# DLRM forward pass with embedding lookup, pairwise dots and top MLP

A Trainium2 kernel in raw Bass, and a series of changes to it. Each change is traced through the code, then its result is given.

The kernel scores 512 samples in four tiles of 128. Seven tables are looked up by one-hot matmuls over the whole batch, the other nineteen by indirect gathers into `emb`, which the tensor engine transposes in six groups per tile through the two `bank_xt` banks; the vector engine copies even groups into `XT` and the scalar engine odd ones. For each sample a 27 by 27 gram matrix goes to `bank_gram`, the vector engine spreads its distinct pairs into `pairs`, and these are transposed through `bank_z` into `zT` for the first layer. The later layers use `bank_z` and `bank_h2`, the biases and Relu are split between the scalar and vector engines, and the results collect in `y_row`. Every dependency between engines is a hand-written semaphore count, such as `transposed`, `xt_ready`, `gram_spread` or `y_ready`.

## The inputs

The reference program's inputs, by name, type and shape:

~~~text
r_dense_features: float32 [512, 128]
ids: int32 [512, 26]
tbl_0: float32 [12500, 128]
tbl_1: float32 [12500, 128]
tbl_2: float32 [1250, 128]
tbl_3: float32 [12500, 128]
tbl_4: float32 [12500, 128]
tbl_5: float32 [125000, 128]
tbl_6: float32 [1000, 128]
tbl_7: float32 [1000, 128]
tbl_8: float32 [1000, 128]
tbl_9: float32 [12500, 128]
tbl_10: float32 [12500, 128]
tbl_11: float32 [1250, 128]
tbl_12: float32 [1000, 128]
tbl_13: float32 [1000, 128]
tbl_14: float32 [12500, 128]
tbl_15: float32 [1250, 128]
tbl_16: float32 [12500, 128]
tbl_17: float32 [12500, 128]
tbl_18: float32 [1250, 128]
tbl_19: float32 [1000, 128]
tbl_20: float32 [1000, 128]
tbl_21: float32 [1000, 128]
tbl_22: float32 [1000, 128]
tbl_23: float32 [1000, 128]
tbl_24: float32 [1000, 128]
tbl_25: float32 [1000, 128]
W_top1: float32 [607, 512]
b_top1: float32 [512]
W_top2: float32 [512, 256]
b_top2: float32 [256]
W_top3: float32 [256, 1]
~~~

## The kernel

This version passes the check below.

~~~python
import concourse.bass as bass
from concourse import mybir
from contextlib import ExitStack
P = 128
NF = 26
D = 128
BATCH = 512
TILES = BATCH // P
SLOTS = NF + 1
ROWS = 32
QUADS = 4
HALF = (SLOTS - 1) // 2
Z_CHUNKS = 3
Z_RUNS = SLOTS // Z_CHUNKS
Z_ROWS = Z_RUNS * HALF
WRAP = SLOTS + HALF
H1, H2 = 512, 256
M1, M2 = H1 // P, H2 // P
PICKED = list(range(19, 26))
GATHERED = [f for f in range(NF) if f not in PICKED]
OH_TABLES = len(PICKED)
G_TABLES = len(GATHERED)
DENSE_SLOT = G_TABLES
OH_SLOT = G_TABLES + 1
VOCAB = 1000
CH = 8
VP = VOCAB // CH
DVE_CH = 6
ACT_CH = CH - DVE_CH
RING = 3
GROUPS = [(0, 4), (4, 8), (8, 12), (12, 15), (15, 18), (18, 20)]
NG = len(GROUPS)
assert GROUPS[-1][1] == OH_SLOT
def dlrm_tower(nc, dense, ids_p, ids_t, tables, w1_pairs, w1_dense, b1, w2, b2, w3, out):
    f32, f32r, i32, u32 = mybir.dt.float32, mybir.dt.float32r, mybir.dt.int32, mybir.dt.uint32
    ALU, ACT = mybir.AluOpType, mybir.ActivationFunctionType
    with ExitStack() as ctx:
        def sb(name, shape, dt=f32):
            return ctx.enter_context(nc.sbuf_tensor(name, shape, dt))
        def bank(name, cols=512):
            return ctx.enter_context(nc.psum_tensor(name, [P, cols], f32))
        def sem(name):
            return ctx.enter_context(nc.semaphore(name))
        def sems(name, n):
            return [sem(f"{name}{i}") for i in range(n)]
        ident = sb("ident", [P, P])
        row_id = sb("row_id", [P, CH])
        neg_row_id = sb("neg_row_id", [P, CH])
        ids_sb = sb("ids_sb", [P, TILES, NF], i32)
        ids_bc = sb("ids_bc", [P, RING, BATCH], i32)
        tab = sb("tab", [P, RING, CH, D])
        tab_hi = sb("tab_hi", [P, RING, CH, D], f32r)
        tab_lo = sb("tab_lo", [P, RING, CH, D], f32r)
        onehot = sb("onehot", [P, RING, CH, BATCH], f32r)
        distance = sb("distance", [P, RING, ACT_CH, BATCH])
        pickedT = sb("pickedT", [P, OH_TABLES, BATCH])
        emb = sb("emb", [P, 2, OH_SLOT, D])
        XT = sb("XT", [P, P, SLOTS])
        denseT = sb("denseT", [P, P])
        Zd = sb("Zd", [P, ROWS * (WRAP + 1)])
        pairs = sb("pairs", [P, SLOTS * HALF])
        zT = sb("zT", [P, Z_CHUNKS, P])
        w1_sb = sb("w1_sb", [P, Z_CHUNKS, H1])
        w1d_sb = sb("w1d_sb", [P, 2, H1])
        w1s_sb = sb("w1s_sb", [P, H1])
        w2_sb = sb("w2_sb", [P, M1, H2])
        w3_sb = sb("w3_sb", [P, M2])
        b1_sb = sb("b1_sb", [P, M1])
        b2_sb = sb("b2_sb", [P, M2])
        h1T = sb("h1T", [P, M1, P])
        h2T = sb("h2T", [P, M2, P])
        y_row = sb("y_row", [1, BATCH])
        bank_xt = [bank("bank_xt0"), bank("bank_xt1")]
        bank_gram = bank("bank_gram", 1024)
        bank_z = bank("bank_z")
        bank_h1 = [bank("bank_h1a"), bank("bank_h1b")]
        bank_h2 = bank("bank_h2")
        ids_loaded = sem("ids_loaded")
        ids_bc_loaded = sems("ids_bc_loaded", OH_TABLES)
        tab_loaded = sems("tab_loaded", OH_TABLES)
        w1d_loaded = sem("w1d_loaded")
        weights_loaded = sem("weights_loaded")
        dense_loaded = sems("dense_loaded", TILES)
        gathered = [sems(f"gathered{a}_", NG) for a in range(2)]
        zeroed = sem("zeroed")
        consts_ready = sem("consts_ready")
        neg_ready = sem("neg_ready")
        pad_zeroed = sem("pad_zeroed")
        picked_laid_0 = sem("picked_laid_0")
        w1s_ready = sem("w1s_ready")
        ids_spread = sem("ids_spread")
        hi_ready = sem("hi_ready")
        lo_ready = sem("lo_ready")
        dve_onehot = sem("dve_onehot")
        act_distance = sem("act_distance")
        act_onehot = sem("act_onehot")
        picked = sem("picked")
        picked_out = sem("picked_out")
        picked_laid = sem("picked_laid")
        transposed = sem("transposed")
        xt_ready = [sem("xt_ready0"), sem("xt_ready1")]
        gram_ready = sem("gram_ready")
        gram_spread = sem("gram_spread")
        pairs_ready = sem("pairs_ready")
        z_ready = sem("z_ready")
        zT_ready = sem("zT_ready")
        h1_sum = sem("h1_sum")
        h1_act = sem("h1_act")
        h1_dve = sem("h1_dve")
        h2_sum = sem("h2_sum")
        h2_act = sem("h2_act")
        h2_dve = sem("h2_dve")
        y_sum = sem("y_sum")
        y_ready = sem("y_ready")
        stored = sem("stored")
        g_dmas = [min(hi, G_TABLES) - lo for lo, hi in GROUPS]
        def wait_ring(eng, k):
            if k >= RING:
                eng.wait_ge(picked, k - RING + 1)
        block = ctx.enter_context(nc.Block())
        @block.sync
        def _(sp):
            def load_dense(t):
                sp.dma_start(emb[:, t % 2, DENSE_SLOT, :], dense[t * P:(t + 1) * P, :]).then_inc(dense_loaded[t], 16)
            def load_ids_bc(k):
                f = PICKED[k]
                sp.dma_start(ids_bc[0:VP, k % RING, :], ids_t[f:f + 1, :].to_broadcast((VP, BATCH))).then_inc(ids_bc_loaded[k], 16)
            def load_table(k):
                sp.dma_start(tab[0:VP, k % RING, :, :],
                             tables[PICKED[k]].rearrange("(p c) d -> p c d", c=CH)).then_inc(tab_loaded[k], 16)
            sp.dma_start(ids_sb[:, :, :], ids_p).then_inc(ids_loaded, 16)
            load_table(0)
            load_ids_bc(1)
            load_ids_bc(2)
            load_table(1)
            load_dense(0)
            load_table(2)
            for k in range(3, OH_TABLES):
                sp.wait_ge(act_onehot, k - RING + 1)
                sp.wait_ge(dve_onehot, 2 * (k - RING + 1))
                load_ids_bc(k)
                sp.wait_ge(lo_ready, k - RING + 1)
                load_table(k)
            load_dense(1)
            sp.wait_ge(picked, 2)
            sp.dma_start(w1d_sb[:, :, :], w1_dense.rearrange("(a p) h -> p a h", p=P)).then_inc(w1d_loaded, 16)
            sp.dma_start(w1_sb[0:Z_ROWS, :, :], w1_pairs.rearrange("(q k) h -> k q h", k=Z_ROWS)).then_inc(weights_loaded, 16)
            sp.dma_start(w2_sb[:, :, :], w2.rearrange("(k p) h -> p k h", p=P)).then_inc(weights_loaded, 16)
            sp.dma_start(b1_sb[:, :], b1).then_inc(weights_loaded, 16)
            sp.dma_start(b2_sb[:, :], b2).then_inc(weights_loaded, 16)
            sp.dma_start(w3_sb[:, :], w3).then_inc(weights_loaded, 16)
            for t in range(2, TILES):
                sp.wait_ge(transposed, (t - 1) * NG)
                load_dense(t)
            sp.wait_ge(y_ready, TILES)
            sp.dma_start(out.rearrange("b o -> o b"), y_row[:, :]).then_inc(stored, 16)
            sp.wait_ge(stored, 16)
        @block.gpsimd
        def _(pool):
            pool.iota(row_id[:, :], pattern=[[1, CH]], base=0, channel_multiplier=CH,
                      allow_small_or_imprecise_dtypes=True).then_inc(consts_ready, 1)
            pool.memset(ident[:, :], 0.0).then_inc(zeroed, 1)
            pool.wait_ge(zeroed, 1)
            pool.affine_select(out=ident[:, :], in_=ident[:, :], compare_op=ALU.not_equal, fill=1.0,
                               base=0, pattern=[[-1, P]], channel_multiplier=1).then_inc(consts_ready, 1)
            pool.wait_ge(ids_loaded, 16)
            for t in range(TILES):
                for g, (lo, hi) in enumerate(GROUPS):
                    if t >= 2:
                        pool.wait_ge(transposed, (t - 2) * NG + g + 1)
                    for slot in range(lo, min(hi, G_TABLES)):
                        f = GATHERED[slot]
                        pool.indirect_dma_start(
                            out=emb[:, t % 2, slot, :], out_offset=None, in_=tables[f][:, :],
                            in_offset=bass.IndirectOffsetOnAxis(ap=ids_sb[:, t, f:f + 1].bitcast(u32), axis=0),
                        ).then_inc(gathered[t % 2][g], 16)
        @block.tensor
        def _(pe):
            def pick_rows(k):
                if k >= 2:
                    pe.wait_ge(picked_out, k - 1)
                for n, part in enumerate((tab_hi, tab_lo)):
                    pe.wait_ge((hi_ready, lo_ready)[n], k + 1)
                    for c in range(CH):
                        if n == 0 and c == 0:
                            pe.wait_ge(dve_onehot, 2 * k + 1)
                        if n == 0 and c == DVE_CH // 2:
                            pe.wait_ge(dve_onehot, 2 * k + 2)
                        if n == 0 and c == DVE_CH:
                            pe.wait_ge(act_onehot, k + 1)
                        last = nc.tensor.matmul(bank_h1[k % 2][:, :], part[0:VP, k % RING, c, :],
                                                onehot[0:VP, k % RING, c, :],
                                                start=(n == 0 and c == 0), stop=(n == 1 and c == CH - 1))
                last.then_inc(picked, 1)
            def transpose_group(t, g):
                lo, hi = GROUPS[g]
                n = t * NG + g
                pe.wait_ge(gathered[t % 2][g], (t // 2 + 1) * 16 * g_dmas[g])
                if g == NG - 1:
                    pe.wait_ge(dense_loaded[t], 16)
                if n >= 2:
                    pe.wait_ge(xt_ready[g % 2], n // 2)
                for slot in range(lo, hi):
                    last = nc.tensor.transpose(bank_xt[g % 2][:, (slot - lo) * P:(slot - lo + 1) * P],
                                               emb[:, t % 2, slot, :], ident[:, :])
                last.then_inc(transposed, 1)
            def tile(t):
                more = t + 1 < TILES
                pe.wait_ge(xt_ready[0], (t + 1) * (NG // 2))
                pe.wait_ge(xt_ready[1], (t + 1) * (NG // 2))
                pe.wait_ge(picked_laid, t + 1)
                if t:
                    pe.wait_ge(gram_spread, t)
                else:
                    pe.wait_ge(picked_laid_0, 1)
                for i in range(P // QUADS):
                    for s in range(QUADS):
                        b = s * ROWS + i
                        last = nc.tensor.matmul(bank_gram[s * ROWS:s * ROWS + SLOTS, i * ROWS:i * ROWS + SLOTS],
                                                XT[:, b, :], XT[:, b, :], start=True, stop=True)
                last.then_inc(gram_ready, 1)
                pe.wait_ge(w1s_ready, 1)
                if t:
                    pe.wait_ge(h1_act, t)
                    pe.wait_ge(h1_dve, t)
                else:
                    pe.wait_ge(picked_out, OH_TABLES)
                sums = [bank_h1[m // 2][:, (m % 2) * P:(m % 2 + 1) * P] for m in range(M1)]
                for m in range(M1):
                    nc.tensor.matmul(sums[m], w1s_sb[:, m * P:(m + 1) * P], denseT[:, :],
                                     start=(m % 2 == 0), stop=False, skip_group_check=True)
                if more:
                    transpose_group(t + 1, 0)
                    transpose_group(t + 1, 1)
                pe.wait_ge(pairs_ready, t + 1)
                if t:
                    pe.wait_ge(h2_act, t)
                for q in range(Z_CHUNKS):
                    last = nc.tensor.transpose(bank_z[0:Z_ROWS, q * P:(q + 1) * P],
                                               pairs[:, q * Z_ROWS:(q + 1) * Z_ROWS], ident[:, :])
                last.then_inc(z_ready, 1)
                if more:
                    transpose_group(t + 1, 2)
                    transpose_group(t + 1, 3)
                pe.wait_ge(zT_ready, t + 1)
                pe.wait_ge(weights_loaded, 16 * 5)
                for m in range(M1):
                    for q in range(Z_CHUNKS):
                        last = nc.tensor.matmul(sums[m], w1_sb[0:Z_ROWS, q, m * P:(m + 1) * P], zT[0:Z_ROWS, q, :],
                                                start=False, stop=(q == Z_CHUNKS - 1), skip_group_check=True)
                    if m % 2:
                        last.then_inc(h1_sum, 1)
                if t:
                    pe.wait_ge(h2_dve, t)
                    pe.wait_ge(y_ready, t)
                for half in range(2):
                    pe.wait_ge((h1_act, h1_dve)[half], t + 1)
                    for m in range(M2):
                        for k in range(2 * half, 2 * half + 2):
                            last = nc.tensor.matmul((bank_z, bank_h2)[m][:, 0:P], w2_sb[:, k, m * P:(m + 1) * P],
                                                    h1T[:, k, :], start=(k == 0), stop=(k == M1 - 1))
                        if half:
                            last.then_inc(h2_sum, 1)
                if more:
                    transpose_group(t + 1, 4)
                    transpose_group(t + 1, 5)
                pe.wait_ge(h2_act, t + 1)
                pe.wait_ge(h2_dve, t + 1)
                for k in range(M2):
                    last = nc.tensor.matmul(bank_h2[0:1, 2 * P:3 * P], w3_sb[:, k:k + 1], h2T[:, k, :],
                                            start=(k == 0), stop=(k == M2 - 1))
                last.then_inc(y_sum, 1)
            pe.wait_ge(consts_ready, 2)
            after = {1: (0,), 2: (1,), 3: (2, 3), 4: (4, 5)}
            for k in range(OH_TABLES):
                pick_rows(k)
                for g in after.get(k, ()):
                    transpose_group(0, g)
            for t in range(TILES):
                tile(t)
        @block.vector
        def _(dve):
            def compare(k):
                dve.wait_ge(ids_spread, k + 1)
                wait_ring(dve, k)
                n = DVE_CH // 2
                ids = bank_gram[0:VP, (k % 2) * BATCH:(k % 2 + 1) * BATCH].rearrange("p (a b) -> p a b", a=1)
                for c in (0, n):
                    rows = row_id[0:VP, c:c + n].rearrange("p (c a) -> p c a", a=1)
                    nc.vector.tensor_tensor(onehot[0:VP, k % RING, c:c + n, :], ids.to_broadcast((VP, n, BATCH)),
                                            rows.to_broadcast((VP, n, BATCH)), ALU.is_equal).then_inc(dve_onehot, 1)
            def take_lo(k):
                dve.wait_ge(hi_ready, k + 1)
                nc.vector.tensor_tensor(tab_lo[0:VP, k % RING, :, :], tab[0:VP, k % RING, :, :],
                                        tab_hi[0:VP, k % RING, :, :].bitcast(f32), ALU.subtract).then_inc(lo_ready, 1)
            def lay_group(t, g):
                lo, hi = GROUPS[g]
                dve.wait_ge(transposed, t * NG + g + 1)
                nc.vector.tensor_copy(XT[:, :, lo:hi].rearrange("p b s -> p s b"),
                                      bank_xt[0][:, 0:(hi - lo) * P].rearrange("p (s b) -> p s b", b=P)
                                      ).then_inc(xt_ready[0], 1)
            def tile(t):
                more = t + 1 < TILES
                dve.wait_ge(gram_ready, t + 1)
                gram = bank_gram[:, :].rearrange("p (i c) -> p c i", c=ROWS)
                zd = Zd[:, 0:ROWS * WRAP].rearrange("p (r c) -> p c r", c=WRAP)
                nc.vector.transpose(zd[:, 0:SLOTS, :], gram[:, 0:SLOTS, :])
                nc.vector.transpose(zd[:, SLOTS:WRAP, :], gram[:, 0:HALF, :]).then_inc(gram_spread, 1)
                dve.wait_ge(gram_spread, t + 1)
                if t:
                    dve.wait_ge(z_ready, t)
                nc.vector.tensor_copy(pairs[:, :].rearrange("p (j s) -> p j s", s=HALF),
                                      Zd[:, :].rearrange("p (r c) -> p r c", c=WRAP + 1)[:, 0:SLOTS, 1:1 + HALF]
                                      ).then_inc(pairs_ready, 1)
                if more:
                    lay_group(t + 1, 0)
                    lay_group(t + 1, 2)
                dve.wait_ge(h1_sum, t * 2 + 2)
                for m in range(M1 // 2, M1):
                    last = nc.vector.tensor_scalar(h1T[:, m, :], bank_h1[1][:, (m % 2) * P:(m % 2 + 1) * P],
                                                   b1_sb[:, m:m + 1], 0.0, ALU.add, ALU.max)
                last.then_inc(h1_dve, 1)
                dve.wait_ge(h2_sum, t * 2 + 2)
                nc.vector.tensor_scalar(h2T[:, 1, :], bank_h2[:, 0:P], b2_sb[:, 1:2], 0.0,
                                        ALU.add, ALU.max).then_inc(h2_dve, 1)
                if more:
                    lay_group(t + 1, 4)
            nc.vector.memset(bank_gram[:, :], 0.0).then_inc(pad_zeroed, 1)
            dve.wait_ge(consts_ready, 1)
            after = {2: 0, 4: 2, 5: 4}
            for k in range(OH_TABLES):
                compare(k)
                take_lo(k)
                if k in after:
                    lay_group(0, after[k])
            dve.wait_ge(w1d_loaded, 16)
            nc.vector.tensor_tensor(w1s_sb[:, :], w1d_sb[:, 0, :], w1d_sb[:, 1, :], ALU.add).then_inc(w1s_ready, 1)
            dve.wait_ge(weights_loaded, 16 * 5)
            for t in range(TILES):
                tile(t)
        @block.scalar
        def _(act):
            def spread_ids(k):
                act.wait_ge(ids_bc_loaded[k], 16)
                if k >= 2:
                    act.wait_ge(dve_onehot, 2 * (k - 1))
                nc.scalar.copy(bank_gram[0:VP, (k % 2) * BATCH:(k % 2 + 1) * BATCH],
                               ids_bc[0:VP, k % RING, :]).then_inc(ids_spread, 1)
            def take_hi(k):
                act.wait_ge(tab_loaded[k], 16)
                wait_ring(act, k)
                nc.scalar.copy(tab_hi[0:VP, k % RING, :, :], tab[0:VP, k % RING, :, :]).then_inc(hi_ready, 1)
            def compare(k):
                for c in range(ACT_CH):
                    nc.scalar.activation(distance[0:VP, k % RING, c, :], ids_bc[0:VP, k % RING, :], ACT.Square,
                                         bias=neg_row_id[0:VP, DVE_CH + c:DVE_CH + c + 1]).then_inc(act_distance, 1)
                act.wait_ge(act_distance, (k + 1) * ACT_CH)
                nc.scalar.activation(onehot[0:VP, k % RING, DVE_CH:CH, :], distance[0:VP, k % RING, :, :], ACT.Relu,
                                     bias=1.0, scale=-1.0).then_inc(act_onehot, 1)
            def take_picked(k):
                act.wait_ge(picked, k + 1)
                nc.scalar.copy(pickedT[:, k, :], bank_h1[k % 2][:, :]).then_inc(picked_out, 1)
            def lay_picked(t, tables, src, done):
                if t:
                    act.wait_ge(gram_ready, t)
                nc.scalar.copy(XT[:, :, OH_SLOT + tables[0]:OH_SLOT + tables[1]].rearrange("p b s -> p s b"),
                               src).then_inc(done, 1)
            def lay_picked_tile(t):
                act.wait_ge(picked_out, OH_TABLES)
                lay_picked(t, (0, OH_TABLES), pickedT[:, :, t * P:(t + 1) * P], picked_laid)
            def lay_group(t, g):
                lo, hi = GROUPS[g]
                act.wait_ge(transposed, t * NG + g + 1)
                if g == NG - 1:
                    nc.scalar.copy(denseT[:, :], bank_xt[1][:, (DENSE_SLOT - lo) * P:(DENSE_SLOT - lo + 1) * P])
                nc.scalar.copy(XT[:, :, lo:hi].rearrange("p b s -> p s b"),
                               bank_xt[1][:, 0:(hi - lo) * P].rearrange("p (s b) -> p s b", b=P)
                               ).then_inc(xt_ready[1], 1)
            def tile(t):
                more = t + 1 < TILES
                if more:
                    lay_picked_tile(t + 1)
                    lay_group(t + 1, 1)
                act.wait_ge(z_ready, t + 1)
                nc.scalar.copy(zT[0:Z_ROWS, :, :].rearrange("p q b -> p (q b)"),
                               bank_z[0:Z_ROWS, 0:Z_CHUNKS * P]).then_inc(zT_ready, 1)
                if more:
                    lay_group(t + 1, 3)
                act.wait_ge(h1_sum, t * 2 + 1)
                for m in range(M1 // 2):
                    last = nc.scalar.activation(h1T[:, m, :], bank_h1[0][:, m * P:(m + 1) * P], ACT.Relu,
                                                bias=b1_sb[:, m:m + 1])
                last.then_inc(h1_act, 1)
                act.wait_ge(h2_sum, t * 2 + 1)
                nc.scalar.activation(h2T[:, 0, :], bank_z[:, 0:P], ACT.Relu, bias=b2_sb[:, 0:1]).then_inc(h2_act, 1)
                if more:
                    lay_group(t + 1, 5)
                act.wait_ge(y_sum, t + 1)
                nc.scalar.copy(y_row[:, t * P:(t + 1) * P], bank_h2[0:1, 2 * P:3 * P]).then_inc(y_ready, 1)
            act.dma_start(ids_bc[0:VP, 0, :], ids_t[PICKED[0]:PICKED[0] + 1, :].to_broadcast((VP, BATCH))
                          ).then_inc(ids_bc_loaded[0], 16)
            act.wait_ge(consts_ready, 1)
            nc.scalar.mul(neg_row_id[:, :], row_id[:, :], -1.0).then_inc(neg_ready, 1)
            act.wait_ge(neg_ready, 1)
            act.wait_ge(pad_zeroed, 1)
            spread_ids(0)
            after = {4: 1, 5: 3, 6: 5}
            for k in range(OH_TABLES):
                if k + 1 < OH_TABLES:
                    spread_ids(k + 1)
                take_hi(k)
                compare(k)
                if k:
                    take_picked(k - 1)
                if k in after:
                    lay_group(0, after[k])
            last = OH_TABLES - 1
            act.wait_ge(picked_out, last)
            lay_picked(0, (0, last), pickedT[:, 0:last, 0:P], picked_laid_0)
            act.wait_ge(picked, OH_TABLES)
            lay_picked(0, (last, last + 1), bank_h1[last % 2][:, 0:P].rearrange("p (s b) -> p s b", s=1), picked_laid)
            take_picked(last)
            act.wait_ge(weights_loaded, 16 * 5)
            for t in range(TILES):
                tile(t)
def pair_rows():
    feature = [1 + f for f in GATHERED] + [0] + [1 + f for f in PICKED]
    order = []
    for j in range(SLOTS):
        for step in range(1, HALF + 1):
            a, b = sorted((feature[j], feature[(j + step) % SLOTS]))
            order.append(D + a * (2 * SLOTS - a - 1) // 2 + (b - a - 1))
    return order
def kernel(**inputs):
    import numpy as np
    import concourse.bacc as bacc
    from concourse import mybir as mb
    from concourse.bass_utils import run_bass_kernel_spmd
    ids = np.asarray(inputs["ids"])
    w1 = np.asarray(inputs["W_top1"])
    n_pairs = SLOTS * HALF
    laid = {
        "dense": np.asarray(inputs["r_dense_features"]),
        "ids_p": ids.reshape(TILES, P, NF).transpose(1, 0, 2),
        "ids_t": ids.transpose(),
        "w1_pairs": w1[np.array(pair_rows())],
        "w1_dense": np.concatenate([w1[0:D], w1[D + n_pairs:]]),
        "b1": np.asarray(inputs["b_top1"]).reshape(M1, P).transpose(),
        "w2": np.asarray(inputs["W_top2"]),
        "b2": np.asarray(inputs["b_top2"]).reshape(M2, P).transpose(),
        "w3": np.asarray(inputs["W_top3"]).reshape(M2, P).transpose(),
    }
    for f in range(NF):
        laid[f"tbl_{f}"] = np.asarray(inputs[f"tbl_{f}"])
    nc = bacc.Bacc("TRN2", target_bir_lowering=False, num_devices=1)
    arrays, args = {}, {}
    for name, a in laid.items():
        a = np.ascontiguousarray(a)
        arrays[f"in_{name}"] = a
        args[name] = nc.dram_tensor(f"in_{name}", a.shape, mb.dt.from_np(a.dtype), kind="ExternalInput").ap()
    out = nc.dram_tensor("out_y", (BATCH, 1), mb.dt.float32, kind="ExternalOutput").ap()
    tables = [args.pop(f"tbl_{f}") for f in range(NF)]
    dlrm_tower(nc, tables=tables, out=out, **args)
    result = run_bass_kernel_spmd(nc, [arrays], core_ids=[0])
    return result.results[0]["out_y"]
~~~

## The check

Each version is built for the chip and then run in the instruction-level simulator with its race detector on. The run must end, and the outputs must be finite and agree with the reference within bounds. A version can fail by a data race (a PSUM bank conflict among them), a semaphore race, a deadlock, NaN or inf, wrong values, a read of memory that it has not written, or a refusal by the build. The simulator fills memory that was never written with NaN and refuses most reads of bytes that still belong to an earlier tile.

## Change 1, to the kernel above

This one passes the check and is taken as given; a later change starts from it.

~~~diff
--- before.py
+++ after.py
@@ -204,6 +204,13 @@
                     last = nc.tensor.transpose(bank_xt[g % 2][:, (slot - lo) * P:(slot - lo + 1) * P],
                                                emb[:, t % 2, slot, :], ident[:, :])
                 last.then_inc(transposed, 1)
+            def keep_warm(n):
+                for _ in range(n):
+                    nc.tensor.transpose(bank_xt[0][:, 0:P], ident[:, :], ident[:, :])
+            def turn_pairs(t, q):
+                pe.wait_ge(pairs_ready, t * Z_CHUNKS + q + 1)
+                nc.tensor.transpose(bank_z[0:Z_ROWS, q * P:(q + 1) * P],
+                                    pairs[:, q * Z_ROWS:(q + 1) * Z_ROWS], ident[:, :]).then_inc(z_ready, 1)
             def tile(t):
                 more = t + 1 < TILES
                 pe.wait_ge(xt_ready[0], (t + 1) * (NG // 2))
~~~

## Change 2, to the kernel above

~~~diff
--- before.py
+++ after.py
@@ -230,8 +230,8 @@
                     nc.tensor.matmul(sums[m], w1s_sb[:, m * P:(m + 1) * P], denseT[:, :],
                                      start=(m % 2 == 0), stop=False, skip_group_check=True)
                 if more:
-                    transpose_group(t + 1, 0)
-                    transpose_group(t + 1, 1)
+                    for g in range(3):
+                        transpose_group(t + 1, g)
                 pe.wait_ge(pairs_ready, t + 1)
                 if t:
                     pe.wait_ge(h2_act, t)
@@ -240,7 +240,6 @@
                                                pairs[:, q * Z_ROWS:(q + 1) * Z_ROWS], ident[:, :])
                 last.then_inc(z_ready, 1)
                 if more:
-                    transpose_group(t + 1, 2)
                     transpose_group(t + 1, 3)
                 pe.wait_ge(zT_ready, t + 1)
                 pe.wait_ge(weights_loaded, 16 * 5)
@@ -250,6 +249,8 @@
                                                 start=False, stop=(q == Z_CHUNKS - 1), skip_group_check=True)
                     if m % 2:
                         last.then_inc(h1_sum, 1)
+                if more:
+                    transpose_group(t + 1, 4)
                 if t:
                     pe.wait_ge(h2_dve, t)
                     pe.wait_ge(y_ready, t)
~~~

The change moves the next tile's `transpose_group(t + 1, 2)` ahead of the `pairs_ready` wait and adds a `transpose_group(t + 1, 4)` call after the `h1_sum` matmuls. Two things are to be checked: whether the `xt_ready[0]` wait of group 2 can be met at its new place, and whether each count of `transposed` still stands for the group that `lay_group` waits for.

With t = 0, group 2 has n = 8 and waits for `xt_ready[0]` at 4. Tile 0 gave three raises. The fourth is `lay_group(1, 0)`, which the vector engine issues after a `pairs` copy that needs only `gram_ready` and `gram_spread`, so this wait is met.

`transposed` stands at 6 when `tile(0)` begins. Groups 0 to 3 bring 10, the added group 4 brings 11, and the unchanged calls for groups 4 and 5 behind the second layer bring 12 and 13. `lay_group(1, 4)` waits for 6 + 4 + 1 = 11, which the added call gives, and follows the vector engine's wait for `h2_sum` at 2. After raising that count the tensor engine goes on to the second group 4, whose wait, `xt_ready[0]` at 10 // 2 = 5, was met by `lay_group(1, 2)`. It therefore writes `bank_xt[0]` while the vector engine copies from it.

`lay_group(1, 5)` also waits for 12, the repeat of group 4. The tensor engine rewrites group 4 before it reaches group 5, so the conflict on `bank_xt[0]` is met first.

Verdict: it fails with a data race.

Result: the version failed with a data race.

~~~text
PsumBankConflict: PSUM bank conflict (core 0): DVE READ(bank_xt0) and the earlier PE WRITE(bank_xt0) both use PSUM bank 0, partitions 0-31, and nothing orders them: the earlier instruction is PE instruction #308 and engine DVE is only synchronized with PE instructions through #305. Two engines may not access one 2048-byte PSUM bank within the same 32-partition quadrant at the same time, reads included and whether or not their bytes overlap (here partitions 0-127 on PE and 0-127 on DVE): the bank is one single-ported RAM per partition and the hardware does not arbitrate. On trn2 the NEFF runs to completion and NRT reports TRAINIUM_NC_ERROR_TYPE_PSUM_COLLISION (NRT_EXEC_COMPLETED_WITH_ERR, code 1004), a colliding read can return corrupted data and a colliding Activation or DVE write is mostly dropped; measured for every pairing of a PE write, an Activation read or write and a DVE read or write in one block, clean across quadrants and across banks. Order the two with a semaphore wait, or put them on different banks. (neuron-cc's scheduler fences such pairs, in a pass concourse does not run; Tile serializes the accesses to each PSUM bank.)
[cut]
~~~

## Change 3, on top of change 1

~~~diff
--- before.py
+++ after.py
@@ -75,6 +75,7 @@
         bank_z = bank("bank_z")
         bank_h1 = [bank("bank_h1a"), bank("bank_h1b")]
         bank_h2 = bank("bank_h2")
+        bank_zq = [bank_z, bank_h2, bank_z]
         ids_loaded = sem("ids_loaded")
         ids_bc_loaded = sems("ids_bc_loaded", OH_TABLES)
         tab_loaded = sems("tab_loaded", OH_TABLES)
@@ -209,7 +210,9 @@
                     nc.tensor.transpose(bank_xt[0][:, 0:P], ident[:, :], ident[:, :])
             def turn_pairs(t, q):
                 pe.wait_ge(pairs_ready, t * Z_CHUNKS + q + 1)
-                nc.tensor.transpose(bank_z[0:Z_ROWS, q * P:(q + 1) * P],
+                if q == 2:
+                    pe.wait_ge(zT_ready, t * Z_CHUNKS + 1)
+                nc.tensor.transpose(bank_zq[q][0:Z_ROWS, 0:P],
                                     pairs[:, q * Z_ROWS:(q + 1) * Z_ROWS], ident[:, :]).then_inc(z_ready, 1)
             def tile(t):
                 more = t + 1 < TILES
@@ -239,27 +242,30 @@
                 if more:
                     transpose_group(t + 1, 0)
                     transpose_group(t + 1, 1)
-                pe.wait_ge(pairs_ready, t + 1)
+                else:
+                    keep_warm(4)
                 if t:
                     pe.wait_ge(h2_act, t)
+                    pe.wait_ge(h2_dve, t)
+                    pe.wait_ge(y_ready, t)
+                turn_pairs(t, 0)
+                if more:
+                    transpose_group(t + 1, 2)
+                else:
+                    keep_warm(4)
+                turn_pairs(t, 1)
+                pe.wait_ge(weights_loaded, 16 * 5)
                 for q in range(Z_CHUNKS):
-                    last = nc.tensor.transpose(bank_z[0:Z_ROWS, q * P:(q + 1) * P],
-                                               pairs[:, q * Z_ROWS:(q + 1) * Z_ROWS], ident[:, :])
-                last.then_inc(z_ready, 1)
-                if more:
-                    transpose_group(t + 1, 2)
-                    transpose_group(t + 1, 3)
-                pe.wait_ge(zT_ready, t + 1)
-                pe.wait_ge(weights_loaded, 16 * 5)
-                for m in range(M1):
-                    for q in range(Z_CHUNKS):
+                    pe.wait_ge(zT_ready, t * Z_CHUNKS + q + 1)
+                    for m in range(M1):
                         last = nc.tensor.matmul(sums[m], w1_sb[0:Z_ROWS, q, m * P:(m + 1) * P], zT[0:Z_ROWS, q, :],
                                                 start=False, stop=(q == Z_CHUNKS - 1), skip_group_check=True)
-                    if m % 2:
-                        last.then_inc(h1_sum, 1)
-                if t:
-                    pe.wait_ge(h2_dve, t)
-                    pe.wait_ge(y_ready, t)
+                        if q == Z_CHUNKS - 1 and m % 2:
+                            last.then_inc(h1_sum, 1)
+                    if q == 0:
+                        turn_pairs(t, 2)
+                if more:
+                    transpose_group(t + 1, 3)
                 for half in range(2):
                     pe.wait_ge((h1_act, h1_dve)[half], t + 1)
                     for m in range(M2):
@@ -271,10 +277,9 @@
                 if more:
                     transpose_group(t + 1, 4)
                     transpose_group(t + 1, 5)
-                pe.wait_ge(h2_act, t + 1)
-                pe.wait_ge(h2_dve, t + 1)
                 for k in range(M2):
-                    last = nc.tensor.matmul(bank_h2[0:1, 2 * P:3 * P], w3_sb[:, k:k + 1], h2T[:, k, :],
+                    pe.wait_ge((h2_act, h2_dve)[k], t + 1)
+                    last = nc.tensor.matmul(bank_z[0:1, 2 * P:3 * P], w3_sb[:, k:k + 1], h2T[:, k, :],
                                             start=(k == 0), stop=(k == M2 - 1))
                 last.then_inc(y_sum, 1)
             pe.wait_ge(consts_ready, 2)
@@ -311,14 +316,17 @@
                 dve.wait_ge(gram_ready, t + 1)
                 gram = bank_gram[:, :].rearrange("p (i c) -> p c i", c=ROWS)
                 zd = Zd[:, 0:ROWS * WRAP].rearrange("p (r c) -> p c r", c=WRAP)
-                nc.vector.transpose(zd[:, 0:SLOTS, :], gram[:, 0:SLOTS, :])
-                nc.vector.transpose(zd[:, SLOTS:WRAP, :], gram[:, 0:HALF, :]).then_inc(gram_spread, 1)
-                dve.wait_ge(gram_spread, t + 1)
-                if t:
-                    dve.wait_ge(z_ready, t)
-                nc.vector.tensor_copy(pairs[:, :].rearrange("p (j s) -> p j s", s=HALF),
-                                      Zd[:, :].rearrange("p (r c) -> p r c", c=WRAP + 1)[:, 0:SLOTS, 1:1 + HALF]
-                                      ).then_inc(pairs_ready, 1)
+                nc.vector.transpose(zd[:, 0:SLOTS, :], gram[:, 0:SLOTS, :]).then_inc(gram_spread, 1)
+                for q in range(Z_CHUNKS):
+                    dve.wait_ge(gram_spread, 2 * t + min(q, 1) + 1)
+                    if t:
+                        dve.wait_ge(z_ready, (t - 1) * Z_CHUNKS + q + 1)
+                    runs = slice(q * Z_RUNS, (q + 1) * Z_RUNS)
+                    nc.vector.tensor_copy(pairs[:, :].rearrange("p (j s) -> p j s", s=HALF)[:, runs, :],
+                                          Zd[:, :].rearrange("p (r c) -> p r c", c=WRAP + 1)[:, runs, 1:1 + HALF]
+                                          ).then_inc(pairs_ready, 1)
+                    if q == 0:
+                        nc.vector.transpose(zd[:, SLOTS:WRAP, :], gram[:, 0:HALF, :]).then_inc(gram_spread, 1)
                 if more:
                     lay_group(t + 1, 0)
                     lay_group(t + 1, 2)
@@ -387,10 +395,11 @@
                 more = t + 1 < TILES
                 if more:
                     lay_picked_tile(t + 1)
-                    lay_group(t + 1, 1)
-                act.wait_ge(z_ready, t + 1)
-                nc.scalar.copy(zT[0:Z_ROWS, :, :].rearrange("p q b -> p (q b)"),
-                               bank_z[0:Z_ROWS, 0:Z_CHUNKS * P]).then_inc(zT_ready, 1)
+                for q in range(Z_CHUNKS):
+                    act.wait_ge(z_ready, t * Z_CHUNKS + q + 1)
+                    nc.scalar.copy(zT[0:Z_ROWS, q, :], bank_zq[q][0:Z_ROWS, 0:P]).then_inc(zT_ready, 1)
+                    if more and q == 1:
+                        lay_group(t + 1, 1)
                 if more:
                     lay_group(t + 1, 3)
                 act.wait_ge(h1_sum, t * 2 + 1)
@@ -403,7 +412,7 @@
                 if more:
                     lay_group(t + 1, 5)
                 act.wait_ge(y_sum, t + 1)
-                nc.scalar.copy(y_row[:, t * P:(t + 1) * P], bank_h2[0:1, 2 * P:3 * P]).then_inc(y_ready, 1)
+                nc.scalar.copy(y_row[:, t * P:(t + 1) * P], bank_z[0:1, 2 * P:3 * P]).then_inc(y_ready, 1)
             act.dma_start(ids_bc[0:VP, 0, :], ids_t[PICKED[0]:PICKED[0] + 1, :].to_broadcast((VP, BATCH))
                           ).then_inc(ids_bc_loaded[0], 16)
             act.wait_ge(consts_ready, 1)
~~~

The change splits the pair copy, its transposes and the `zT` copies into three chunks, spreads these over `bank_z` and `bank_h2`, and moves the last product to `bank_z`. Two things are to be checked: whether both reads of `bank_gram` end before the next tile's matmuls write it, and whether every region of `bank_z` and `bank_h2` is read before it is overwritten.

The vector engine now raises `gram_spread` twice per tile, while the tensor engine waits for it at t. The same `tile(t)` first waits for `xt_ready[0]` at 3t + 3. That count is completed by `lay_group(t, 4)`, which ends the vector engine's tile t - 1. Earlier in that tile, with q = 1, the engine has passed `dve.wait_ge(gram_spread, 2 * t + min(q, 1) + 1)`, which there means 2t. Both reads of `bank_gram` are therefore complete before the gram matmuls.

Before `turn_pairs(t, 0)` the tensor engine waits for `h2_act`, `h2_dve` and `y_ready` at t, which closes the earlier tile's reads of both banks. Chunk 2 overwrites chunk 0 in `bank_z` after `zT_ready` at 3t + 1. The second layer writes both banks after 3t + 3, with all three `zT` copies done. The last product enters `bank_z` after `h2_act` at t + 1.

`keep_warm` runs only in the last tile, after `xt_ready[0]` at 12 has closed the final copy out of `bank_xt[0]`.

Verdict: it passes the check.

Result: the version passed the check.

## Change 4, on top of change 3

~~~diff
--- before.py
+++ after.py
@@ -220,7 +220,7 @@
                 pe.wait_ge(xt_ready[1], (t + 1) * (NG // 2))
                 pe.wait_ge(picked_laid, t + 1)
                 if t:
-                    pe.wait_ge(gram_spread, t)
+                    pe.wait_ge(gram_spread, 2 * t)
                 else:
                     pe.wait_ge(picked_laid_0, 1)
                 for i in range(P // QUADS):
@@ -266,6 +266,9 @@
                         turn_pairs(t, 2)
                 if more:
                     transpose_group(t + 1, 3)
+                if t:
+                    pe.wait_ge(h2_dve, t)
+                    pe.wait_ge(y_ready, t)
                 for half in range(2):
                     pe.wait_ge((h1_act, h1_dve)[half], t + 1)
                     for m in range(M2):
~~~

The change raises the tensor engine's `gram_spread` wait from `t` to `2 * t` and adds waits on `h2_dve` and `y_ready` before the second layer's matmuls. Two things are to be checked: whether `gram_spread` reaches `2 * t` without work queued behind that wait, and whether `h2_dve` and `y_ready` can reach `t` before the tensor engine passes the added waits.

The two `nc.vector.transpose` calls of a tile each raise `gram_spread`, so tile t - 1 ends at 2t. To reach its second transpose, that tile waits for `gram_ready` at t, for `gram_spread` at 2t - 1, which its own first transpose raises, and, when t is 2 or more, for `z_ready` at 3t - 5, from tile t - 2. The tensor engine raises `gram_ready` to t in its tile t - 1. All of this stands ahead of the wait in its tile t.

The same `tile(t)` has already passed `pe.wait_ge(h2_dve, t)` and `pe.wait_ge(y_ready, t)` before `turn_pairs(t, 0)`. The counts only rise, so the added pair is met when it is reached. The first pair is reachable as well: `h2_dve` becomes t after `h2_sum` at 2t, and `y_ready` becomes t after `y_sum` at t. Before that copy the scalar engine's `lay_group(t, 5)` needs `transposed` at 6t + 6. The tensor engine raises all three within tile t - 1, so no circle forms.

Verdict: it passes the check.

Result: the version passed the check.

## Change 5, on top of change 3

~~~diff
--- before.py
+++ after.py
@@ -220,7 +220,7 @@
                 pe.wait_ge(xt_ready[1], (t + 1) * (NG // 2))
                 pe.wait_ge(picked_laid, t + 1)
                 if t:
-                    pe.wait_ge(gram_spread, t)
+                    pe.wait_ge(gram_spread, 2 * t)
                 else:
                     pe.wait_ge(picked_laid_0, 1)
                 for i in range(P // QUADS):
~~~

The change raises the count of `gram_spread` that the tensor engine awaits before a later tile's gram matmuls from `t` to `2 * t`. Two things are to be checked: whether `2 * t` is the count at which both of the earlier tile's reads of `bank_gram` are complete, and whether the vector engine can reach that count without tensor work queued behind the wait.

A vector tile reads `bank_gram` in two instructions, the transposes of `gram[:, 0:SLOTS, :]` and `gram[:, 0:HALF, :]`, and each carries `.then_inc(gram_spread, 1)`. The second of them in tile t - 1 brings the count to 2t: 2, 4 and 6 for t = 1, 2 and 3. As the PSUM page of the Trainium skill states, an increment attached to an engine instruction fires on its completion. At 2t both reads are over.

Between the two transposes stands the copy of chunk 0, which waits for `gram_spread` at 2t - 1 and, from t = 2 on, for `z_ready` at 3t - 5; the tensor engine raised the latter in tile t - 2. The first transpose needs `gram_ready` at t, raised in tile t - 1. The tensor engine also comes to this line only after `xt_ready[0]` at 3t + 3, completed by `lay_group(t, 4)`. The vector engine issues that copy after its own q = 1 wait for `gram_spread` at 2t. The count therefore already stands at 2t on arrival.

Verdict: it passes the check.

Result: the version passed the check.

## Change 6, to the kernel above

~~~diff
--- before.py
+++ after.py
@@ -240,7 +240,6 @@
                                                pairs[:, q * Z_ROWS:(q + 1) * Z_ROWS], ident[:, :])
                 last.then_inc(z_ready, 1)
                 if more:
-                    transpose_group(t + 1, 2)
                     transpose_group(t + 1, 3)
                 pe.wait_ge(zT_ready, t + 1)
                 pe.wait_ge(weights_loaded, 16 * 5)
@@ -250,6 +249,8 @@
                                                 start=False, stop=(q == Z_CHUNKS - 1), skip_group_check=True)
                     if m % 2:
                         last.then_inc(h1_sum, 1)
+                if more:
+                    transpose_group(t + 1, 4)
                 if t:
                     pe.wait_ge(h2_dve, t)
                     pe.wait_ge(y_ready, t)
~~~

The change removes the `transpose_group(t + 1, 2)` call after the `z_ready` transposes and adds a `transpose_group(t + 1, 4)` call after the `h1_sum` matmuls. Two things are to be checked: whether `bank_xt[0]` holds group 2 of the next tile when `lay_group(t + 1, 2)` reads it, and whether each write of `bank_xt[0]` waits for the copy of the group before it.

For tile t + 1 the tensor engine now issues groups 0, 1, 3 and 4, then 4 again and 5 from the unchanged lines behind the second layer. With t = 0 the counts 7 to 12 of `transposed` stand for groups 0, 1, 3, 4, 4, 5. `lay_group(1, 2)` waits for 6 + 2 + 1 = 9, which group 3 raises after writing `bank_xt[1]`. The last write of `bank_xt[0]` is then group 0, so the copy into `XT` slots 8 to 11 takes the embeddings of slots 0 to 3.

The first group 4 has n = 10 and waits for `xt_ready[0]` at 5, raised by `lay_group(1, 2)`. The second waits for the same 5, but `lay_group(1, 4)` waits for `transposed` at 11, the second's own raise, so no copy lies between the two writes, which carry the same data. Group 5 brings 12, as `lay_group(1, 5)` expects.

The counts of six per tile still match. In tiles 1 to 3 the rows of tables 8 to 11 are replaced by those of tables 0 to 3, and every pair product with these slots is wrong.

Verdict: it gives wrong values.

Result: the version gave wrong values.

~~~text
output 0 (512, 1): relative error 1.186e-01 (under 2e-2 is asked for); farthest at (449, 0): 0.23792237043380737 for 0.3651554584503174
~~~
